# A change to a kernel

A Trainium2 kernel in raw Bass. Each change is traced through the code before it is run; then its result is given, and at the end why.

## The inputs

From the reference program:

~~~python
kernel_name = 'mk_adj_ffn_d1_adj_r2_2343b5'
~~~

The reference program's inputs, by name, type and shape:

~~~text
x: float32 [2048, 512]
adj: float32 [2048, 2048]
L0_gnn_W: float32 [8, 512, 64]
L0_gnn_a1: float32 [8, 64]
L0_gnn_a2: float32 [8, 64]
L0_gnn_W1: float32 [256, 512]
L0_gnn_b1: float32 [256]
L0_gnn_W2: float32 [128, 256]
L0_gnn_b2: float32 [128]
L0_gnn_W3: float32 [256, 128]
L0_gnn_b3: float32 [256]
L0_gnn_W4: float32 [512, 256]
L0_gnn_b4: float32 [512]
L0_ffn_gate_W: float32 [512, 8]
L0_ffn_gate_b: float32 [8]
L0_ffn_expert_W: float32 [8, 512, 512]
L0_ffn_expert_b: float32 [8, 512]
~~~

## The kernel

This version passes the check below. Parts that the changes do not touch are left out, as marked.

~~~python
from contextlib import ExitStack
import concourse.bass as bass
from concourse import mybir
ALU = mybir.AluOpType
ACT = mybir.ActivationFunctionType
AX = mybir.AxisListType
F32 = mybir.dt.float32
F32R = mybir.dt.float32r
BF16 = mybir.dt.bfloat16
RMAX = bass.bass_isa.ReduceOp.max
P = 128
N = 2048
F = 512
H = 8
D = 64
DX = D + 1
NT = N // P
KF = F // P
CH = 512
NC = N // CH
TC = CH // P
E = 8
# ... lines 23 to 26 left out
ALPHA = 0.2
LN_EPS = 1e-5
GATE_EPS = 1e-4
W_THRES = 0.1
TOPK = 2
NS = (TOPK * N + E * (P - 1)) // P
XR = 3
STEEP = float(2 ** 64)
def layer_kernel(nc, x, adj_t, w, a1, a2, w1, b1, w2, b2, w3, b3, w4, b4,
                 gate_w, gate_b, expert_w, expert_b, ident, head_pick, before, route, prefix, out):
    with ExitStack() as whole:
        def sb(stack, name, shape, dt=F32, side=None):
            return stack.enter_context(nc.sbuf_tensor(name, shape, dt, side=side))
        def ps(stack, name, shape, dt=F32):
# ... lines 41 to 47 stand in the diff
        xn2_d = nc.dram_tensor("xn2_d", (N, F), F32).ap()
        y_d = nc.dram_tensor("y_d", (NS * P, F), F32).ap()
        adj_tiles = adj_t.rearrange("(t p) i -> p t i", p=P)
        sums_kept = ExitStack()
        num = sb(sums_kept, "num", [P, NT, H, DX], side="right")
        colsum = sb(sums_kept, "colsum", [P, H, DX], side="right")
        attention = ExitStack()
        scale = sb(attention, "scale", [P, NT, H, 2])
        adj_bf = sb(attention, "adj_bf", [P, 2, NT, CH], BF16)
        steep_d = sb(attention, "steep_d", [P, NT, H])
        s_rows3 = sb(attention, "s_rows3", [96, N], BF16)
        pick = sb(attention, "pick", [96, H + 1, P], BF16)
        adj_in = sb(attention, "adj_in", [P, 2, CH])
        rows = adj_bf[0:2 * H, 1].rearrange("p t i -> p (t i)").bitcast(F32)[:, 0:N]
        with ExitStack() as st:
            xs = sb(st, "xs", [P, NT, F])
            xt_hi = sb(st, "xt_hi", [P, 2, KF, CH], F32R)
            xt_lo = sb(st, "xt_lo", [P, 2, KF, CH], F32R)
            xn = sb(st, "xn", [P, TC, F])
            adj_in2 = sb(st, "adj_in2", [P, 2, CH])
            w_raw = sb(st, "w_raw", [P, KF, F])
# ... lines 69 to 90 stand in the diff
            wh_done, wh_out, rows_done, rows_out = sem("wh_done"), sem("wh_out"), sem("rows_done"), sem("rows_out")
            ones_done = sem("ones_done")
# ... lines 93 to 107 stand in the diff
                        sp.dma_start((adj_in, adj_in2)[j % 2][:], adj_tiles[:, j * 2:(j + 1) * 2, 0:CH]).then_inc(a0_in[j % 2], 16)
                @block.gpsimd
                def _(pool):
                    pool.memset(half[:], -0.5).then_inc(half_done, 1)
                    pool.memset(eps[:], LN_EPS).then_inc(half_done, 1)
# ... lines 113 to 185 stand in the diff
                    def turn(k):
                        for u in range(TC):
                            pe.wait_ge(xn_done, k * TC + u + 1)
                            for f in range(KF):
                                mm = pe.transpose(p_x[:, f, u * P:(u + 1) * P],
# ... lines 191 to 224 stand in the diff
            dmax = sb(st, "dmax", [P, H])
            dtop = sb(st, "dtop", [P, H])
            ex = sb(st, "ex", [P, 2, NT, H])
            q = sb(st, "q", [P, NT, H])
# ... lines 229 to 256 stand in the diff
                    for t in range(NT):
                        mm = pe.transpose(p_sd[:, t, :], rows[:, t * P:(t + 1) * P], id_sb[0:2 * H, 0:2 * H])
                    mm.then_inc(sd_done, 1)
                    pe.wait_ge(ones_s, 1)
                    for t in range(NT):
                        mm = pe.matmul(p_cs[:], ones[:], num[:, t, :, 0:D], start=(t == 0), stop=(t == NT - 1))
                    mm.then_inc(cs_done, 1)
# ... lines 264 to 270 stand in the diff
                    dve.tensor_reduce(dmax[:], sd[:, :, H:2 * H].rearrange("p t h -> p h t"), AX.X, ALU.max).then_inc(dmax_done, 1)
                    dve.tensor_scalar(steep_d[:], sd[:, :, H:2 * H], STEEP, None, ALU.mult).then_inc(m_step, 1)
                    dve.wait_ge(dtop_done, 1)
                    top = dtop[:].rearrange("p (a h) -> p a h", a=1).broadcast_to([P, NT, H])
                    dve.tensor_tensor(ex[:, 0], sd[:, :, H:2 * H], top, ALU.subtract).then_inc(arg_done, 1)
                    dve.tensor_tensor(q[:], sd[:, :, 0:H], top, ALU.add).then_inc(m_step, 1)
                    dve.wait_ge(m_step, 2)
                    dve.scalar_tensor_tensor(m[:], q[:], ALPHA, q[:], ALU.mult, ALU.max).then_inc(m_step, 1)
# ... lines 279 to 304 stand in the diff
                def _(pool):
# ... lines 306 to 340 stand in the diff
            m1 = sb(st, "m1", [P, NG, JG, CH], BF16)
            m0 = sb(st, "m0", [P, RB, JG, CH], BF16)
            sums = sb(st, "sums", [P, 2, TC, 2, DX])
            fill = sb(st, "fill", [P, CH], BF16)
            empty = sb(st, "empty", [P, TC])
            mean = sb(st, "mean", [P, TC, DX])
            p_acc = ps(st, "p_acc", [P, TC, CH])
            p_s = ps(st, "p_s", [P, 2, CH])
            adj_in_s, conv_done = sem("adj_in_s"), sem("conv_done")
            s_ready, relu_done, m1_ready, m1_used, m0_ready = (
                sem("s_ready"), sem("relu_done"), sem("m1_ready"), sem("m1_used"), sem("m0_ready"))
            tiles_done, acc_read, sums_used, scaled, fill_s = (
                sem("tiles_done"), sem("acc_read"), sem("sums_used"), sem("scaled"), sem("fill_s"))
            DXX = 2 * PARTS * DX
            def heads(eng, body):
                with eng.Fori(0, NC // 2) as cc:
                    for cb in range(2):
                        with eng.Fori(0, H // 2) as hh:
                            for hb in range(2):
                                body((cc * 2 + cb) * H + hh * 2 + hb, cc * 2 + cb, hh * 2 + hb, hb, cb)
            with nc.Block() as block:
                @block.sync
                def _(sp):
                    for c in range(1, NC):
                        with sp.Fori(0, NT // 2) as j:
                            sp.wait_ge(conv_done, (c - 1) * (NT // 2) + 1 + j)
                            sp.dma_start(adj_in[:], adj_tiles[:, bass.ds(j * 2, 2), c * CH:(c + 1) * CH]).then_inc(adj_in_s, 16)
                @block.gpsimd
                def _(pool):
                    pool.sem_inc(conv_done, 1)
                    pool.sem_inc(sums_used, 3)
                    def scale_head(n, c, h, hb):
                        pool.wait_ge(acc_read, TC * n + 2 * TC)
                        pool.tensor_tensor(sums[:, hb], sums[:, hb],
                                           scale[:, c * TC:(c + 1) * TC, h, :].unsqueeze(3).broadcast_to([P, TC, 2, DX]),
                                           ALU.mult).then_inc(scaled, 1)
                        mine = num[:, c * TC:(c + 1) * TC, h, :]
                        pool.wait_ge(scaled, 4 * n + 1)
                        pool.tensor_tensor(mine, sums[:, hb, :, 0, :], sums[:, hb, :, 1, :], ALU.add).then_inc(sums_used, 1)
                        pool.wait_ge(sums_used, n + 4)
                        pool.tensor_scalar(empty[:], num[:, c * TC:(c + 1) * TC, h, D], 0.0, None, ALU.is_equal).then_inc(scaled, 1)
                        pool.wait_ge(scaled, 4 * n + 2)
                        pool.tensor_tensor(mean[:], colsum[:, h:h + 1, :].broadcast_to([P, TC, DX]),
                                           empty[:].unsqueeze(2).broadcast_to([P, TC, DX]), ALU.mult).then_inc(scaled, 1)
                        pool.wait_ge(scaled, 4 * n + 3)
                        pool.tensor_tensor(mine, mine, mean[:], ALU.add).then_inc(scaled, 1)
                    for c in range(NC):
                        if c >= 1 and c < NC - 1:
                            pool.wait_ge(m0_ready, c * H * NG + NG)
                        for h in range(H):
                            if c < NC - 1:
# ... lines 392 to 396 left out
                def _(act):
                    act.sem_inc(relu_done, 2 * NG * JG)
                    def body(n, c, h, hb, cb):
                        act.wait_ge(s_ready, n + 1)
                        for g in range(NG):
                            act.wait_ge(m1_used, n * NG + g + 1)
                            act.wait_ge(m0_ready, n * NG + g + 1)
                            for j in range(JG):
                                t = g * JG + j
                                act.activation(m1[:, g, j, :], p_s[:, hb, :], ACT.Relu, scale=STEEP,
                                               bias=steep_d[:, t, bass.ds(h, 1)]).then_inc(relu_done, 1)
                    heads(act, body)
                @block.vector
                def _(dve):
                    dve.sem_inc(m0_ready, NG)
                    dve.memset(fill[:], 0.0).then_inc(fill_s, 1)
                    def evacuate(n, hb):
                        dve.wait_ge(sums_used, n + 1)
                        for i in range(TC):
                            dve.wait_ge(tiles_done, n * HT + TC + i + 1)
                            dve.tensor_reduce(sums[:, 1 - hb, i], p_acc[:, i, 0:DXX].rearrange("p (m k d) -> p m d k", m=2, k=PARTS),
                                              AX.X, ALU.add).then_inc(acc_read, 1)
                    def body(n, c, h, hb, cb):
                        dve.wait_ge(conv_done, c * (NT // 2) + 1)
                        for g in range(NG):
                            edges = adj_bf[:, cb, g * JG:(g + 1) * JG, :]
                            dve.wait_ge(relu_done, (n * NG + g) * JG + (2 * NG + 1) * JG)
                            dve.tensor_tensor(m1[:, g], m1[:, g], edges, ALU.min).then_inc(m1_ready, 1)
                            dve.wait_ge(tiles_done, (n * NG + g) * TC + TC)
                            dve.wait_ge(m1_ready, n * NG + g + 1)
                            dve.tensor_tensor(m0[:, g % RB], edges, m1[:, g], ALU.subtract).then_inc(m0_ready, 1)
                            if g == 0:
                                evacuate(n, hb)
                    heads(dve, body)
                    evacuate(NC * H, 0)
                @block.tensor
# ... lines 433 to 442 stand in the diff
                                pe.wait_ge(relu_done, n * NG * JG + 2 * NG * JG)
                                pe.matmul(p_s[:, 1 - hb, :], pick[:, bass.ds(h + 1, 1), :].rearrange("p a c -> p (a c)"),
                                          s_rows3[:, bass.ds(c * CH, CH)], start=True, stop=True).then_inc(s_ready, 1)
                            pe.wait_ge(m1_ready, n * NG + g + 1)
                            for i in range(TC):
                                if g == 0:
                                    pe.wait_ge(acc_read, n * TC + i + 1)
                                for j in range(JG):
                                    mm = pe.matmul(p_acc[:, i, 0:DXX // 2], m1[:, g, j, i * P:(i + 1) * P],
                                                   uv[:, g * JG + j, bass.ds(h, 1), 0].rearrange("p a k d -> p (a k d)"),
                                                   start=(g == 0 and j == 0), stop=False, skip_group_check=True)
                            mm.then_inc(m1_used, 1)
                            pe.wait_ge(m0_ready, n * NG + g + 1 + NG)
                            for i in range(TC):
                                for j in range(JG):
                                    mm = pe.matmul(p_acc[:, i, DXX // 2:DXX], m0[:, g % RB, j, i * P:(i + 1) * P],
                                                   uv[:, g * JG + j, bass.ds(h, 1), 1].rearrange("p a k d -> p (a k d)"),
                                                   start=False, stop=(g == NG - 1 and j == JG - 1), skip_group_check=True)
                                mm.then_inc(tiles_done, 1)
# ... lines 462 to 464 left out
        x2 = sb(late, "x2", [P, NT, F])
# ... lines 466 to 471 left out
        ew_raw = sb(raw_kept, "ew_raw", [P, E, KF, F])
        ew_in, small_in, xn2_out = sem("ew_in"), sem("small_in"), sem("xn2_out")
        with ExitStack() as st:
            layers = [("w1", w1, F, F1), ("w2", w2, F1, F2), ("w3", w3, F2, F3), ("w4", w4, F3, F), ("gate", gate_w, F, E)]
# ... lines 476 to 479 left out
            b4_sb = sb(st, "b4_sb", [P, F])
            h_sb = sb(st, "h_sb", [P, TC, F])
            e_sb = sb(st, "e_sb", [P, TC, F])
            et_hi = sb(st, "et_hi", [P, KF, CH], F32R)
            et_lo = sb(st, "et_lo", [P, KF, CH], F32R)
            y_f = sb(st, "y_f", [P, 2, CH])
            y_hi = sb(st, "y_hi", [P, 2, CH], F32R)
            y_lo = sb(st, "y_lo", [P, 2, CH], F32R)
            rden = sb(st, "rden", [P, TC, H])
            stats = sb(st, "stats2", [P, TC, 6])
            mv = sb(st, "mv2", [P, TC, 2])
            rstd = sb(st, "rstd2", [P, TC])
            half = sb(st, "half2", [P, TC])
            eps = sb(st, "eps2", [P, TC])
            p_t = ps(st, "p_t", [P, KF, CH])
            p_m = ps(st, "p_m", [P, 4, CH])
            raw_in = [sem(f"raw_in{i}") for i in range(5)]
            b_in, raw_hi, raw_lo = sem("b_in"), sem("raw_hi"), sem("raw_lo")
            xb_in = [sem(f"xb_in{c}") for c in range(NC)]
            half_s, h_step, exp_s = sem("half_s"), sem("h_step"), sem("exp_s")
            turned, e_hi, e_lo = sem("turned"), sem("e_hi"), sem("e_lo")
            mm_done, y_act, y_cut = sem("mm_done"), sem("y_act"), sem("y_cut")
            xb_s, x2_s, stat_s, mean_s, var_s, rstd_s = (
                sem("xb_s"), sem("x2_s"), sem("stat_s"), sem("mean_s"), sem("var_s"), sem("rstd_s"))
            xn2_s, turned2, n_hi, n_lo, g_done, g_out = (
                sem("xn2_s"), sem("turned2"), sem("n_hi"), sem("n_lo"), sem("g_done"), sem("g_out"))
# ... lines 506 to 510 left out
            def spare(c):
                return num[:, c * TC:(c + 1) * TC].rearrange("p t h d -> p (t h d)")[:, 0:TC * F].rearrange("p (t f) -> p t f", f=F)
            def steps(stage_parts):
                for k in range(NC + 2):
                    for lag, part in stage_parts:
                        if 0 <= k - lag < NC:
                            part(k - lag)
            with nc.Block() as block:
                @block.sync
                def _(sp):
                    for i, (name, src, k, m_) in enumerate(layers):
# ... lines 522 to 528 left out
                    def load(c):
                        sp.wait_ge(h_step, c * 5 + 2)
                        sp.dma_start(spare(c), x_tiles[:, c * TC:(c + 1) * TC, :]).then_inc(xb_in[c], 16)
                        for e in range(c * E // NC, (c + 1) * E // NC):
                            sp.dma_start(ew_raw[:, e], expert_w[e].rearrange("(k p) f -> p k f", p=P)).then_inc(ew_in, 16)
# ... lines 534 to 536 left out
                    steps([(0, load), (2, store_norm)])
                @block.gpsimd
                def _(pool):
                    pool.memset(half[:], -0.5).then_inc(half_s, 1)
                    pool.memset(eps[:], LN_EPS).then_inc(half_s, 1)
                    pool.wait_ge(b_in, 64)
                    pool.wait_ge(half_s, 2)
                    def residual(c):
                        pool.wait_ge(xb_in[c], 16)
                        pool.tensor_tensor(spare(c), spare(c), b4_sb[:].unsqueeze(1).broadcast_to([P, TC, F]), ALU.add).then_inc(xb_s, 1)
                    def deviation(c):
                        pool.wait_ge(mean_s, TC * (c + 1))
                        pool.tensor_tensor(rstd[:], mv[:, :, 1], eps[:], ALU.add).then_inc(var_s, 1)
                        pool.wait_ge(var_s, c + 1)
                        pool.tensor_tensor(rstd[:], rstd[:], half[:], ALU.pow).then_inc(rstd_s, 1)
                    steps([(0, residual), (1, deviation)])
                @block.vector
                def _(dve):
                    for i, (name, src, k, m_) in enumerate(layers):
                        dve.wait_ge(raw_hi, i + 1)
                        dve.tensor_tensor(cut[name][1][:], raw[name], cut[name][0][:].bitcast(F32), ALU.subtract).then_inc(raw_lo, 1)
                    def heads_out(c):
                        mine = num[:, c * TC:(c + 1) * TC]
                        dve.reciprocal(rden[:], mine[:, :, :, D]).then_inc(h_step, 1)
# ... lines 561 to 563 left out
                        dve.tensor_tensor(h_sb[:].rearrange("p t (h d) -> p t h d", h=H), mine[:, :, :, 0:D],
                                          rden[:].unsqueeze(3).broadcast_to([P, TC, H, D]), ALU.mult).then_inc(h_step, 1)
                        dve.wait_ge(h_step, c * 5 + 2)
                        dve.tensor_scalar(e_sb[:], h_sb[:], 0.0, None, ALU.min).then_inc(h_step, 1)
                    def elu(c):
                        dve.wait_ge(exp_s, c + 1)
                        dve.scalar_tensor_tensor(h_sb[:], h_sb[:], 0.0, e_sb[:], ALU.max, ALU.add).then_inc(h_step, 1)
                        dve.wait_ge(h_step, c * 5 + 4)
                        dve.tensor_scalar(h_sb[:], h_sb[:], -1.0, None, ALU.add).then_inc(h_step, 1)
                    def enc_lo(c):
                        for f in range(KF):
                            dve.wait_ge(e_hi, c * KF + f + 1)
                            dve.tensor_tensor(et_lo[:, f, :], p_t[:, f, :], et_hi[:, f, :].bitcast(F32), ALU.subtract).then_inc(e_lo, 1)
                    def hidden_lo(c, first, slots):
                        for n, slot in enumerate(slots, first):
                            dve.wait_ge(y_act, c * 10 + 2 * n + 2)
                            dve.tensor_tensor(y_lo[:, slot, :], y_f[:, slot, :], y_hi[:, slot, :].bitcast(F32), ALU.subtract).then_inc(y_cut, 1)
                    def layer_out(c):
                        dve.wait_ge(xb_s, c + 1)
                        for i in range(TC):
                            dve.wait_ge(mm_done, c * 9 + 6 + i)
                            dve.tensor_tensor(x2[:, c * TC + i, :], p_m[:, i, :], spare(c)[:, i, :], ALU.add).then_inc(x2_s, 1)
                        for i in range(TC):
                            dve.wait_ge(x2_s, c * TC + i + 1)
                            dve.bn_stats(stats[:, i, :], x2[:, c * TC + i, :]).then_inc(stat_s, 1)
                        for i in range(TC):
                            dve.wait_ge(stat_s, c * TC + i + 1)
                            dve.bn_aggr(mv[:, i, :], stats[:, i, :]).then_inc(mean_s, 1)
# ... lines 592 to 635 left out
                def _(pe):
                    pe.wait_ge(raw_lo, len(layers))
                    def product(dst, name, o, k, hi, lo):
                        w_h, w_l = cut[name]
                        for n, (l, r) in enumerate([(w_h, hi), (w_l, hi), (w_h, lo)]):
                            for f in range(k):
                                mm = pe.matmul(dst, l[:, f, o * P:(o + 1) * P], r[:, f, :], start=(n + f == 0), stop=(n == 2 and f == k - 1))
                        return mm
                    def turn(src, done):
                        for f in range(KF):
                            for i in range(TC):
                                mm = pe.transpose(p_t[:, f, i * P:(i + 1) * P], src[:, i, f * P:(f + 1) * P], id_sb[:])
                            mm.then_inc(done, 1)
# ... lines 649 to 668 left out
                    def layer4(c):
# ... lines 670 to 673 left out
                        for i in range(TC):
                            for n, (l, r) in enumerate([(y_hi, w_h), (y_hi, w_l), (y_lo, w_h)]):
                                for f in range(2):
                                    mm = pe.matmul(p_m[:, i, :], l[:, f, i * P:(i + 1) * P], r[:, f, :],
# ... lines 678 to 684 left out
                    def gate(c):
                        pe.wait_ge(n_lo, (c + 1) * KF)
                        w_h, w_l = cut["gate"]
                        for i in range(TC):
                            for n, (l, r) in enumerate([(et_hi, w_h), (et_hi, w_l), (et_lo, w_h)]):
                                for f in range(KF):
                                    mm = pe.matmul(p_m[:, 3, i * E:(i + 1) * E], l[:, f, i * P:(i + 1) * P], r[:, f, :],
# ... lines 692 to 696 left out
        with ExitStack() as st:
            ew_lo = sb(st, "ew_lo", [P, E, KF, F], F32R)
            ew_hi = sb(st, "ew_hi", [P, E, KF, F], F32R)
            xt_hi = sb(st, "xt_hi2", [P, XR, F], F32R)
            xt_lo = sb(st, "xt_lo2", [P, XR, F], F32R)
# ... lines 702 to 754 left out
            with nc.Block() as block:
# ... lines 756 to 790 left out
                def _(act):
                    act.wait_ge(ew_in, 16 * E)
                    def cut_hi(e):
                        act.activation(ew_hi[:, e], ew_raw[:, e], ACT.Copy).then_inc(ewhi_s, 1)
# ... lines 795 to 808 left out
                def _(dve):
# ... lines 810 to 814 left out
                    def cut_lo(e):
                        dve.wait_ge(ewhi_s, e + 1)
                        dve.tensor_tensor(ew_lo[:, e], ew_raw[:, e], ew_hi[:, e].bitcast(F32), ALU.subtract).then_inc(ewlo_s, 1)
# ... lines 818 to 891 left out
                    def lo(s, r):
# ... lines 893 to 913 left out
                def _(pe):
# ... lines 915 to 918 left out
                    for t in range(NT):
                        mm = pe.matmul(counts[:, t + 1:, :], prefix_sb[:, 1, :], sel_bf[:, t:t + 1, :].broadcast_to([P, NT - t, E]),
# ... lines 921 to 924 left out
                    for i in range(2 * NT):
                        mm = pe.matmul(p_r[:, 256:256 + 2 * NS], one_r[:, i, :], one_q[:, i].rearrange("p a s -> p (a s)"),
                                       start=(i == 0), stop=(i == 2 * NT - 1))
                    mm.then_inc(node_done, 1)
                    def turn(k, r):
                        pe.wait_ge(xg_in[r], k * 16 + 16)
                        for f in range(KF):
                            mm = pe.transpose(p_t[:, r, f * P:(f + 1) * P], xg[:, r, f * P:(f + 1) * P], id_sb[:])
                        mm.then_inc(turned3, 1)
                    def body(s, k, r, last):
# ... lines 935 to 939 left out
                        for f in range(KF):
                            hi, lo = xt_hi[:, r, f * P:(f + 1) * P], xt_lo[:, r, f * P:(f + 1) * P]
# ... lines 942 to 944 left out
                            mm = pe.matmul(p_y[:, r, :], lo, w_h, start=False, stop=(f == KF - 1))
# ... lines 946 to 991 left out
~~~

## The check

Each version is built for the chip and then run in the instruction-level simulator with its race detector on. The run must end, and the outputs must be finite and agree with the reference within bounds. A version can fail by a data race, a semaphore race, a deadlock, NaN or inf, wrong values, a read of memory that it has not written, or a refusal by the build. The simulator fills memory that was never written with NaN and refuses most reads of bytes that still belong to an earlier tile. The race detector takes semaphore waits and drains, with what follows from them, as order. Queue order serves between TensorE's matmuls and transposes, except in the row-tile case below; on another engine it does not order a compute instruction's write after an earlier compute instruction's read, whatever the distance. It also counts as data races, when nothing orders them, two engines on one PSUM bank and 32-partition quadrant, reads included; two matmuls from different row tiles of one tiling mode into one bank and quadrant; and two Pool instructions in which different Q7 cores both read or both write the same 16 partitions, the cores being counted from each operand's start partition. A wait on an engine's compute instruction covers its earlier compute instructions. Most reads of SBUF or PSUM bytes last written under another tensor's name are refused, padding included.

## Change 1, to the kernel above

~~~diff
--- before.py
+++ after.py
@@ -41,7 +41,6 @@
             return stack.enter_context(nc.psum_tensor(name, shape, dt))
         def sem(name):
             return whole.enter_context(nc.semaphore(name))
-        carried = sem("carried")
         id_sb = sb(whole, "id_sb", [P, P])
         x_tiles = x.rearrange("(t p) f -> p t f", p=P)
         out_tiles = out.rearrange("(t p) f -> p t f", p=P)
@@ -69,22 +68,26 @@
             w_hi = sb(st, "w_hi", [P, KF, F], F32R)
             w_lo = sb(st, "w_lo", [P, KF, F], F32R)
             a_in = sb(st, "a_in", [P, 2, F])
-            wa_prod = sb(st, "wa_prod", [P, KF, F])
+            wa_prod = sb(st, "wa_prod", [P, 2, KF, F])
             wa = sb(st, "wa", [P, KF, 2 * H])
             wa_hi = sb(st, "wa_hi", [P, KF, 2 * H], F32R)
             wa_lo = sb(st, "wa_lo", [P, KF, 2 * H], F32R)
-            stats = sb(st, "stats", [P, TC, 6])
-            mv = sb(st, "mv", [P, TC, 2])
-            rstd = sb(st, "rstd", [P, TC])
+            stats = sb(st, "stats", [P, NT, 6])
+            mv = sb(st, "mv", [P, NT, 2])
+            rstd = sb(st, "rstd", [P, NT])
             half = sb(st, "half", [P, TC])
             eps = sb(st, "eps", [P, TC])
+            rest = sb(st, "rest", [H, CH])
+            part2 = sb(st, "part2", [H, CH], BF16)
             p_x = ps(st, "p_x", [P, KF, CH])
             p_wh = ps(st, "p_wh", [P, 2, F])
             p_rows = ps(st, "p_rows", [2 * H, CH])
             id_in, w_in, a_in_s = sem("id_in"), sem("w_in"), sem("a_in_s")
-            x_in = [sem("x_in0"), sem("x_in1")]
+            x_in = [sem(f"x_in{k}") for k in range(NC)]
+            stat_done, zero_s, p1_s, rest_s, p2_s = sem("stat_done"), sem("zero_s"), sem("p1_s"), sem("rest_s"), sem("p2_s")
             a0_in, a0_read = [sem("a0_in0"), sem("a0_in1")], sem("a0_read")
             whi_done, wlo_done, wa_step, wa_cut = sem("whi_done"), sem("wlo_done"), sem("wa_step"), sem("wa_cut")
+            wa_sum = sem("wa_sum")
             half_done, var_done, mean_done, rstd_done, xn_done = (
                 sem("half_done"), sem("var_done"), sem("mean_done"), sem("rstd_done"), sem("xn_done"))
             xt_done, xhi_done, xlo_done = sem("xt_done"), sem("xhi_done"), sem("xlo_done")
@@ -93,15 +96,15 @@
             with nc.Block() as block:
                 @block.sync
                 def _(sp):
-                    for g in range(2):
-                        sp.dma_start(xs[:, g * TC:(g + 1) * TC, :], x_tiles[:, g * TC:(g + 1) * TC, :]).then_inc(x_in[g], 16)
+                    def load(k):
+                        sp.dma_start(xs[:, k * TC:(k + 1) * TC, :], x_tiles[:, k * TC:(k + 1) * TC, :]).then_inc(x_in[k], 16)
+                    load(0)
+                    sp.dma_start(w_raw[:], w.rearrange("(k p) c -> p k c", p=P)).then_inc(w_in, 16)
                     sp.dma_start(id_sb[:], ident).then_inc(id_in, 16)
-                    sp.dma_start(w_raw[:], w.rearrange("(k p) c -> p k c", p=P)).then_inc(w_in, 16)
                     sp.dma_start(a_in[:, 0, :], a1.partition_broadcast(P)).then_inc(a_in_s, 16)
                     sp.dma_start(a_in[:, 1, :], a2.partition_broadcast(P)).then_inc(a_in_s, 16)
-                    for g in range(2, NC):
-                        sp.wait_ge(x_in[g % 2], 16)
-                        sp.dma_start(xs[:, g * TC:(g + 1) * TC, :], x_tiles[:, g * TC:(g + 1) * TC, :]).then_inc(x_in[g % 2], 16)
+                    for k in range(1, NC):
+                        load(k)
                     for j in range(NT // 2):
                         if j >= 2:
                             sp.wait_ge(a0_read, j - 1)
@@ -113,73 +116,120 @@
                     pool.memset(num[:, :, :, D:DX], 1.0).then_inc(ones_done, 1)
                     pool.memset(colsum[:, :, D:DX], float(N)).then_inc(ones_done, 1)
                     pool.wait_ge(half_done, 2)
-                    def group(k):
+                    def deviation(k):
+                        mine = rstd[:, k * TC:(k + 1) * TC]
                         pool.wait_ge(mean_done, TC * (k + 1))
-                        pool.tensor_tensor(rstd[:], mv[:, :, 1], eps[:], ALU.add).then_inc(var_done, 1)
+                        pool.tensor_tensor(mine, mv[:, k * TC:(k + 1) * TC, 1], eps[:], ALU.add).then_inc(var_done, 1)
                         pool.wait_ge(var_done, k + 1)
-                        pool.tensor_tensor(rstd[:], rstd[:], half[:], ALU.pow).then_inc(rstd_done, 1)
-                    with pool.Fori(0, NC) as k:
-                        group(k)
+                        pool.tensor_tensor(mine, mine, half[:], ALU.pow).then_inc(rstd_done, 1)
+                    deviation(0)
+                    pool.wait_ge(w_in, 16)
+                    pool.wait_ge(a_in_s, 32)
+                    for i in range(2):
+                        pool.tensor_tensor(wa_prod[:, i], w_raw[:], a_in[:, i:i + 1, :].broadcast_to([P, KF, F]), ALU.mult).then_inc(wa_step, 1)
+                        if i == 0:
+                            deviation(1)
+                    for k in range(2, NC):
+                        deviation(k)
                     for j in range(NT // 2):
                         pool.wait_ge(a0_in[j % 2], 16 * (j // 2 + 1))
                         pool.tensor_scalar(adj_bf[:, 0, j * 2:(j + 1) * 2, :], (adj_in, adj_in2)[j % 2][:], 0.0, None, ALU.is_gt).then_inc(a0_read, 1)
                 @block.vector
                 def _(dve):
-                    def group(gg, b):
-                        k = gg * 2 + b
-                        dve.wait_ge(x_in[b], 16 * (gg + 1))
-                        dve.sem_inc(carried, 1)
+                    def statistics(k):
+                        dve.wait_ge(x_in[k], 16)
+                        tiles = range(k * TC, (k + 1) * TC)
+                        for t in tiles:
+                            dve.bn_stats(stats[:, t, :], xs[:, t, :]).then_inc(stat_done, 1)
+                        for t in tiles:
+                            dve.wait_ge(stat_done, t + 1)
+                            dve.bn_aggr(mv[:, t, :], stats[:, t, :]).then_inc(mean_done, 1)
+                    def normalise(k):
+                        dve.wait_ge(rstd_done, k + 1)
+                        if k:
+                            dve.wait_ge(xt_done, k * KF)
                         for u in range(TC):
-                            dve.bn_stats(stats[:, u, :], xs[:, bass.ds(k * TC + u, 1), :].rearrange("p a f -> p (a f)")).then_inc(wa_step, 1)
-                        for u in range(TC):
-                            dve.wait_ge(wa_step, k * TC + u + 5)
-                            dve.sem_inc(carried, 1)
-                            dve.bn_aggr(mv[:, u, :], stats[:, u, :]).then_inc(mean_done, 1)
-                        dve.wait_ge(rstd_done, k + 1)
-                        for u in range(TC):
-                            xv = xs[:, bass.ds(k * TC + u, 1), :].rearrange("p a f -> p (a f)")
-                            dve.tensor_scalar(xn[:, u, :], xv, mv[:, u, 0:1], rstd[:, u:u + 1], ALU.subtract, ALU.mult).then_inc(xn_done, 1)
+                            t = k * TC + u
+                            dve.tensor_scalar(xn[:, u, :], xs[:, t, :], mv[:, t, 0:1], rstd[:, t:t + 1], ALU.subtract, ALU.mult).then_inc(xn_done, 1)
+                    def cut_lo(k):
                         for f in range(KF):
                             dve.wait_ge(xhi_done, k * KF + f + 1)
-                            dve.tensor_tensor(xt_lo[:, b, f, :], p_x[:, f, :], xt_hi[:, b, f, :].bitcast(F32),
+                            dve.tensor_tensor(xt_lo[:, k % 2, f, :], p_x[:, f, :], xt_hi[:, k % 2, f, :].bitcast(F32),
                                               ALU.subtract).then_inc(xlo_done, 1)
-                    dve.wait_ge(w_in, 16)
-                    dve.wait_ge(a_in_s, 32)
-                    for i in range(2):
-                        if i:
-                            dve.wait_ge(wa_step, 2)
-                        dve.tensor_tensor(wa_prod[:], w_raw[:], a_in[:, i:i + 1, :].broadcast_to([P, KF, F]),
-                                          ALU.mult).then_inc(wa_step, 1)
-                        dve.wait_ge(wa_step, 2 * i + 1)
-                        dve.tensor_reduce(wa[:, :, i * H:(i + 1) * H], wa_prod[:].rearrange("p k (h d) -> p k h d", h=H),
-                                          AX.X, ALU.add).then_inc(wa_step, 1)
+                    def logit_weight(i):
+                        dve.wait_ge(wa_step, i + 1)
+                        dve.tensor_reduce(wa[:, :, i * H:(i + 1) * H], wa_prod[:, i].rearrange("p k (h d) -> p k h d", h=H),
+                                          AX.X, ALU.add).then_inc(wa_sum, 1)
+                    def cut_rows(k):
+                        here = slice(k * CH, (k + 1) * CH)
+                        dve.wait_ge(p1_s, k + 1)
+                        if k:
+                            dve.wait_ge(rest_s, 4 * k)
+                        dve.tensor_tensor(rest[:], rows[0:H, here], s_rows3[0:H, here], ALU.subtract).then_inc(rest_s, 1)
+                        dve.wait_ge(rest_s, 4 * k + 1)
+                        if k:
+                            dve.wait_ge(p2_s, k)
+                        dve.tensor_copy(part2[:], rest[:]).then_inc(rest_s, 1)
+                        dve.wait_ge(rest_s, 4 * k + 2)
+                        dve.tensor_tensor(rest[:], rest[:], part2[:], ALU.subtract).then_inc(rest_s, 1)
+                        dve.wait_ge(rest_s, 4 * k + 3)
+                        dve.tensor_copy(s_rows3[64:64 + H, here], rest[:]).then_inc(rest_s, 1)
+                    dve.memzero(s_rows3[:].bitcast(mybir.dt.uint32)).then_inc(zero_s, 1)
+                    statistics(0)
+                    normalise(0)
                     dve.wait_ge(whi_done, 1)
                     dve.tensor_tensor(w_lo[:], w_raw[:], w_hi[:].bitcast(F32), ALU.subtract).then_inc(wlo_done, 1)
-                    dve.wait_ge(wa_step, 4)
+                    cut_lo(0)
+                    statistics(1)
+                    logit_weight(0)
+                    normalise(1)
+                    logit_weight(1)
+                    dve.wait_ge(wa_sum, 2)
                     dve.tensor_copy(wa_hi[:], wa[:]).then_inc(wa_cut, 1)
                     dve.wait_ge(wa_cut, 1)
                     dve.tensor_tensor(wa_lo[:], wa[:], wa_hi[:].bitcast(F32), ALU.subtract).then_inc(wa_cut, 1)
-                    with dve.Fori(0, NC // 2) as gg:
-                        for b in range(2):
-                            group(gg, b)
+                    statistics(2)
+                    for k in range(1, NC):
+                        cut_lo(k)
+                        if k + 1 < NC:
+                            normalise(k + 1)
+                        if k + 2 < NC:
+                            statistics(k + 2)
+                        cut_rows(k - 1)
+                    cut_rows(NC - 1)
                 @block.scalar
                 def _(act):
                     act.wait_ge(w_in, 16)
                     act.activation(w_hi[:], w_raw[:], ACT.Copy).then_inc(whi_done, 1)
-                    def group(gg, b):
-                        k = gg * 2 + b
+                    def cut_hi(k):
                         for f in range(KF):
                             act.wait_ge(xt_done, k * KF + f + 1)
-                            act.activation(xt_hi[:, b, f, :], p_x[:, f, :], ACT.Copy).then_inc(xhi_done, 1)
+                            act.activation(xt_hi[:, k % 2, f, :], p_x[:, f, :], ACT.Copy).then_inc(xhi_done, 1)
+                    def wh_copy(k, tiles):
+                        for u in tiles:
+                            t = k * TC + u
+                            act.wait_ge(wh_done, t + 1)
+                            act.activation(num[:, t, :, 0:D], p_wh[:, u % 2, :].rearrange("p (h d) -> p h d", h=H), ACT.Copy).then_inc(wh_out, 1)
+                    def rows_copy(k):
+                        here = slice(k * CH, (k + 1) * CH)
                         act.wait_ge(rows_done, k + 1)
-                        act.activation(rows[:, bass.ds(k * CH, CH)], p_rows[:], ACT.Copy).then_inc(rows_out, 1)
-                        for u in range(TC):
-                            act.wait_ge(wh_done, k * TC + u + 1)
-                            act.activation(num[:, bass.ds(k * TC + u, 1), :, 0:D].rearrange("p a h d -> p (a h) d"),
-                                           p_wh[:, u % 2, :].rearrange("p (h d) -> p h d", h=H), ACT.Copy).then_inc(wh_out, 1)
-                    with act.Fori(0, NC // 2) as gg:
-                        for b in range(2):
-                            group(gg, b)
+                        act.activation(rows[:, here], p_rows[:], ACT.Copy).then_inc(rows_out, 1)
+                        act.wait_ge(rows_out, k + 1)
+                        act.activation(s_rows3[0:H, here], rows[0:H, here], ACT.Copy).then_inc(p1_s, 1)
+                    def second_part(k):
+                        act.wait_ge(rest_s, 4 * k + 2)
+                        act.activation(s_rows3[32:32 + H, k * CH:(k + 1) * CH], part2[:], ACT.Copy).then_inc(p2_s, 1)
+                    cut_hi(0)
+                    act.wait_ge(zero_s, 1)
+                    for k in range(NC):
+                        wh_copy(k, (0, 1))
+                        if k + 1 < NC:
+                            cut_hi(k + 1)
+                        wh_copy(k, (2, 3))
+                        if k:
+                            second_part(k - 1)
+                        rows_copy(k)
+                    second_part(NC - 1)
                 @block.tensor
                 def _(pe):
                     pe.wait_ge(id_in, 16)
@@ -191,34 +241,34 @@
                                                   xn[:, u, f * P:(f + 1) * P], id_sb[:])
                                 if u == TC - 1:
                                     mm.then_inc(xt_done, 1)
-                    def products(k, b, first):
-                        pe.wait_ge(xlo_done, (k + 1) * KF)
-                        if not first:
-                            pe.wait_ge(rows_out, k)
-                        for n, (l, r) in enumerate([(wa_hi, xt_hi), (wa_hi, xt_lo), (wa_lo, xt_hi)]):
-                            for f in range(KF):
-                                mm = pe.matmul(p_rows[:], l[:, f, :], r[:, b, f, :], start=(n + f == 0), stop=(n == 2 and f == KF - 1))
-                        mm.then_inc(rows_done, 1)
-                        for u in range(TC):
-                            if not (first and u < 2):
+                    def wh(k, tiles):
+                        for u in tiles:
+                            if k * TC + u >= 2:
                                 pe.wait_ge(wh_out, k * TC + u - 1)
                             for f in range(KF):
-                                hi, lo = (t[:, b, f, u * P:(u + 1) * P] for t in (xt_hi, xt_lo))
+                                hi, lo = (t[:, k % 2, f, u * P:(u + 1) * P] for t in (xt_hi, xt_lo))
                                 pe.matmul(p_wh[:, u % 2, :], hi, w_hi[:, f, :], start=(f == 0), stop=False)
                                 pe.matmul(p_wh[:, u % 2, :], hi, w_lo[:, f, :], start=False, stop=False)
                                 mm = pe.matmul(p_wh[:, u % 2, :], lo, w_hi[:, f, :], start=False, stop=(f == KF - 1))
                             mm.then_inc(wh_done, 1)
+                    def logits(k):
+                        if k:
+                            pe.wait_ge(rows_out, k)
+                        for n, (l, r) in enumerate([(wa_hi, xt_hi), (wa_hi, xt_lo), (wa_lo, xt_hi)]):
+                            for f in range(KF):
+                                mm = pe.matmul(p_rows[:], l[:, f, :], r[:, k % 2, f, :], start=(n + f == 0), stop=(n == 2 and f == KF - 1))
+                        mm.then_inc(rows_done, 1)
                     turn(0)
                     pe.wait_ge(wlo_done, 1)
-                    pe.wait_ge(wa_cut, 2)
-                    products(0, 0, True)
-                    pe.wait_ge(xlo_done, KF)
-                    turn(1)
-                    products(1, 1, False)
-                    with pe.Fori(1, NC // 2) as gg:
-                        for b in range(2):
-                            turn(gg * 2 + b)
-                            products(gg * 2 + b, b, False)
+                    for k in range(NC):
+                        pe.wait_ge(xlo_done, (k + 1) * KF)
+                        wh(k, (0, 1))
+                        if k + 1 < NC:
+                            turn(k + 1)
+                        wh(k, (2, 3))
+                        if k == 0:
+                            pe.wait_ge(wa_cut, 2)
+                        logits(k)
         uv = sb(attention, "uv", [P, NT, H, 2, PARTS, DX], BF16)
         with ExitStack() as st:
             sd = sb(st, "sd", [P, NT, 2 * H])
@@ -229,28 +279,33 @@
             m = sb(st, "m", [P, NT, H])
             arg = sb(st, "arg", [P, NT, H, 2])
             ones = sb(st, "ones", [P, P])
-            part2 = sb(st, "part2", [H, N], BF16)
             pick_in = sb(st, "pick_in", [96, (H + 1) * P])
-            wgt = sb(st, "wgt", [P, 2, 2, H, DX])
+            wgt = sb(st, "wgt", [P, 2, 2, 2, H, DX])
             p_sd = ps(st, "p_sd", [P, NT, 2 * H])
             p_cs = ps(st, "p_cs", [P, F])
             sd_done, sd_out, dmax_done, dtop_done = sem("sd_done"), sem("sd_out"), sem("dmax_done"), sem("dtop_done")
             arg_done, m_step, ex_done, scale_done = sem("arg_done"), sem("m_step"), sem("ex_done"), sem("scale_done")
-            rest_s, p1_s, p2_s, zero_s, pick_s, pickb_s = (sem("rest_s"), sem("p1_s"), sem("p2_s"), sem("zero_s"),
-                                                          sem("pick_s"), sem("pickb_s"))
+            pick_s, pickb_s = sem("pick_s"), sem("pickb_s")
             shift_s = sem("shift_s")
             ones_s, cs_done, cs_out = sem("ones_s"), sem("cs_done"), sem("cs_out")
             wgt_done, cut1, rest1, cut2, cut3 = sem("wgt_done"), sem("cut1"), sem("rest1"), sem("cut2"), sem("cut3")
+            def part(t, s, i):
+                return uv[:, bass.ds(t, 1), :, s, i, :].rearrange("p a h d -> p (a h) d")
+            def skewed(eng, ahead_of, behind):
+                ahead_of(0, 0)
+                with eng.Fori(0, NT // 2 - 1) as tt:
+                    for b in range(2):
+                        ahead_of(tt * 2 + b + 1, 1 - b)
+                        behind(tt * 2 + b, b)
+                ahead_of(NT - 1, 1)
+                behind(NT - 2, 0)
+                behind(NT - 1, 1)
             with nc.Block() as block:
                 @block.sync
                 def _(sp):
                     sp.dma_start(pick_in[:], head_pick).then_inc(pick_s, 16)
-                    sp.wait_ge(p1_s, 1)
-                    sp.dma_start(s_rows3[H:H + 1, 0:N - CH], s_rows3[0:1, CH:N]).then_inc(shift_s, 16)
-                    sp.wait_ge(p2_s, 1)
-                    sp.dma_start(s_rows3[32 + H:33 + H, 0:N - CH], s_rows3[32:33, CH:N]).then_inc(shift_s, 16)
-                    sp.wait_ge(rest_s, 4)
-                    sp.dma_start(s_rows3[64 + H:65 + H, 0:N - CH], s_rows3[64:65, CH:N]).then_inc(shift_s, 16)
+                    for q in range(0, 96, 32):
+                        sp.dma_start(s_rows3[q + H:q + H + 1, 0:N - CH], s_rows3[q:q + 1, CH:N]).then_inc(shift_s, 16)
                     sp.wait_ge(shift_s, 48)
                 @block.tensor
                 def _(pe):
@@ -264,7 +319,6 @@
                 @block.vector
                 def _(dve):
                     dve.memset(ones[:], 1.0).then_inc(ones_s, 1)
-                    dve.memzero(s_rows3[:].bitcast(mybir.dt.uint32)).then_inc(zero_s, 1)
                     dve.wait_ge(sd_done, 1)
                     dve.tensor_copy(sd[:], p_sd[:]).then_inc(sd_out, 1)
                     dve.wait_ge(sd_out, 1)
@@ -279,26 +333,18 @@
                     dve.wait_ge(m_step, 3)
                     dve.tensor_tensor(arg[:, :, :, 0], q[:], m[:], ALU.subtract).then_inc(m_step, 1)
                     dve.scalar_tensor_tensor(arg[:, :, :, 1], q[:], ALPHA, m[:], ALU.mult, ALU.subtract).then_inc(m_step, 1)
-                    dve.sem_inc(rest1, 2)
-                    dve.sem_inc(cut3, 2)
-                    with dve.Fori(0, NT) as t:
+                    dve.sem_inc(rest1, 4)
+                    dve.sem_inc(cut3, 4)
+                    def rest_of(t, b):
                         for s in range(2):
                             dve.wait_ge(cut1, 2 * t + s + 1)
                             dve.wait_ge(cut3, 2 * t + s + 1)
-                            first = uv[:, bass.ds(t, 1), :, s, 0, :].rearrange("p a h d -> p (a h) d")
-                            dve.tensor_tensor(wgt[:, 1, s], wgt[:, 0, s], first, ALU.subtract).then_inc(rest1, 1)
+                            dve.tensor_tensor(wgt[:, b, 1, s], wgt[:, b, 0, s], part(t, s, 0), ALU.subtract).then_inc(rest1, 1)
+                    def third_of(t, b):
                         for s in range(2):
                             dve.wait_ge(cut2, 2 * t + s + 1)
-                            second, third = (uv[:, bass.ds(t, 1), :, s, i, :].rearrange("p a h d -> p (a h) d") for i in (1, 2))
-                            dve.tensor_tensor(third, wgt[:, 1, s], second, ALU.subtract).then_inc(cut3, 1)
-                    dve.wait_ge(p1_s, 1)
-                    dve.tensor_tensor(rows[0:H, :], rows[0:H, :], s_rows3[0:H, :], ALU.subtract).then_inc(rest_s, 1)
-                    dve.wait_ge(rest_s, 1)
-                    dve.tensor_copy(part2[:], rows[0:H, :]).then_inc(rest_s, 1)
-                    dve.wait_ge(rest_s, 2)
-                    dve.tensor_tensor(rows[0:H, :], rows[0:H, :], part2[:], ALU.subtract).then_inc(rest_s, 1)
-                    dve.wait_ge(rest_s, 3)
-                    dve.tensor_copy(s_rows3[64:64 + H, :], rows[0:H, :]).then_inc(rest_s, 1)
+                            dve.tensor_tensor(part(t, s, 2), wgt[:, b, 1, s], part(t, s, 1), ALU.subtract).then_inc(cut3, 1)
+                    skewed(dve, rest_of, third_of)
                     dve.wait_ge(cs_done, 1)
                     dve.tensor_copy(colsum[:, :, 0:D], p_cs[:].rearrange("p (h d) -> p h d", h=H)).then_inc(cs_out, 1)
                 @block.gpsimd
@@ -306,35 +352,33 @@
                     pool.wait_ge(dmax_done, 1)
                     pool.partition_all_reduce(dtop[:], dmax[:], P, RMAX).then_inc(dtop_done, 1)
                     pool.wait_ge(ex_done, 2)
-                    with pool.Fori(0, NT) as t:
-                        for s in range(2):
-                            pool.wait_ge(rest1, 2 * t + s + 1)
-                            pool.tensor_tensor(wgt[:, 0, s], num[:, bass.ds(t, 1), :, :].rearrange("p a h d -> p (a h) d"),
-                                               ex[:, s, bass.ds(t, 1), :].rearrange("p a h -> p (a h)").unsqueeze(2).broadcast_to([P, H, DX]),
-                                               ALU.mult).then_inc(wgt_done, 1)
+                    with pool.Fori(0, NT // 2) as tt:
+                        for b in range(2):
+                            for s in range(2):
+                                t = tt * 2 + b
+                                pool.wait_ge(rest1, 2 * t + s + 1)
+                                pool.tensor_tensor(wgt[:, b, 0, s], num[:, bass.ds(t, 1), :, :].rearrange("p a h d -> p (a h) d"),
+                                                   ex[:, s, bass.ds(t, 1), :].rearrange("p a h -> p (a h)").unsqueeze(2).broadcast_to([P, H, DX]),
+                                                   ALU.mult).then_inc(wgt_done, 1)
                 @block.scalar
                 def _(act):
-                    act.wait_ge(zero_s, 1)
-                    act.activation(s_rows3[0:H, :], rows[0:H, :], ACT.Copy).then_inc(p1_s, 1)
                     act.wait_ge(arg_done, 1)
                     act.activation(ex[:, 1], ex[:, 0], ACT.Exp, scale=ALPHA).then_inc(ex_done, 1)
                     act.wait_ge(ex_done, 1)
                     act.activation(ex[:, 0], ex[:, 0], ACT.Exp).then_inc(ex_done, 1)
                     act.wait_ge(m_step, 5)
                     act.activation(scale[:], arg[:], ACT.Exp).then_inc(scale_done, 1)
-                    with act.Fori(0, NT) as t:
+                    def first_of(t, b):
                         for s in range(2):
                             act.wait_ge(wgt_done, 2 * t + s + 1)
-                            act.activation(uv[:, bass.ds(t, 1), :, s, 0, :].rearrange("p a h d -> p (a h) d"),
-                                           wgt[:, 0, s], ACT.Copy).then_inc(cut1, 1)
+                            act.activation(part(t, s, 0), wgt[:, b, 0, s], ACT.Copy).then_inc(cut1, 1)
+                    def second_of(t, b):
                         for s in range(2):
-                            act.wait_ge(rest1, 2 * t + s + 3)
-                            act.activation(uv[:, bass.ds(t, 1), :, s, 1, :].rearrange("p a h d -> p (a h) d"),
-                                           wgt[:, 1, s], ACT.Copy).then_inc(cut2, 1)
+                            act.wait_ge(rest1, 2 * t + s + 5)
+                            act.activation(part(t, s, 1), wgt[:, b, 1, s], ACT.Copy).then_inc(cut2, 1)
+                    skewed(act, first_of, second_of)
                     act.wait_ge(pick_s, 16)
                     act.activation(pick[:], pick_in[:].rearrange("p (h c) -> p h c", h=H), ACT.Copy).then_inc(pickb_s, 1)
-                    act.wait_ge(rest_s, 2)
-                    act.activation(s_rows3[32:32 + H, :], part2[:], ACT.Copy).then_inc(p2_s, 1)
         RB = 2
         HT = NG * TC
         with ExitStack() as st:
@@ -433,10 +477,10 @@
                 def _(pe):
                     pe.sem_inc(m1_used, NG)
                     pe.sem_inc(tiles_done, TC)
+                    pe.matmul(p_s[:, 0, :], pick[:, 0, :], s_rows3[:, 0:CH], start=True, stop=True).then_inc(s_ready, 1)
                     pe.wait_ge(fill_s, 1)
                     for i in range(TC):
                         pe.matmul(p_acc[:, i, :], fill[:, 0:P], fill[:], start=True, stop=True).then_inc(tiles_done, 1)
-                    pe.matmul(p_s[:, 0, :], pick[:, 0, :], s_rows3[:, 0:CH], start=True, stop=True).then_inc(s_ready, 1)
                     def body(n, c, h, hb, cb):
                         for g in range(NG):
                             if g == 1:
~~~

### Trace

1. The diff, in order.
- `carried` goes.
- `wa_prod` gets 2 slots. `stats`, `mv` and `rstd` grow to NT. `rest` is new, and `part2` moves up and shrinks to [H, CH]. `x_in` becomes four semaphores. `stat_done` and `wa_sum` are new. `zero_s`, `p1_s`, `rest_s` and `p2_s` move up.
- Sync: load order changes.
- Pool: takes the `wa_prod` products and works on `rstd` slices.
- DVE: split into `statistics`, `normalise`, `cut_lo`, `cut_rows`, with the `s_rows3` memzero.
- ACT: split into `cut_hi`, `wh_copy`, `rows_copy`, `second_part`.
- PE: `turn(k+1)` sits inside `wh(k)`.
- Second block: `wgt` double-buffered, `skewed` loops, three shift DMAs without waits.
- Third block: the first `p_s` matmul moves before the fills.

2. Space, first stage, in bytes per partition.
- `id_sb` 512; `num` 33280; `colsum` 2080.
- Attention: 1024+32768+512+4096+2304+4096 = 44800.
- `st`: `xs` 32768, `xt_hi`/`xt_lo` 32768, `xn` 8192, `adj_in2` 4096, `w_raw`/`w_hi`/`w_lo` 24576, `a_in` 4096, `wa_prod` 16384, the `wa` trio 768, `stats` to `eps` 608, `rest` 2048, `part2` 1024. That is 127328.
- Total 208000, against about 208 KiB (the Trainium skill's SBUF page: 224 less 16 KiB). It fits with about 4800 left, more than rounding of the small tiles takes.

3. Space, second stage, taking PARTS as 3 from the parts 0, 1, 2 written. `uv` is 99840. `wgt` is 16640, `pick_in` 4608, the others shown about 4700. With 80672 carried, the sum is near 206400, under the limit. PSUM in the first stage stays 4+2+1 banks.

4. Are inputs ready? `x_in[k]` takes one DMA each and `statistics(k)` waits 16. Pool waits `w_in` 16 and `a_in_s` 32 before `wa_prod`. The DVE no longer waits `w_in` before `w_lo`, but it waits `whi_done` 1, and ACT waited `w_in` 16 before that instruction. The order follows through.

5. Statistics. Tile t waits `stat_done` t+1, and the order of calls is 0,1,2,3, so counts match tiles. `deviation(k)` waits `mean_done` 4(k+1): 4, 8, 12, 16. The in-place pow waits `var_done` k+1. `normalise(k)` waits `rstd_done` k+1, which carries `mean_done` and so the DVE's own `mv` writes. Slots are per tile, leaving no reuse.

6. Is `xn` overwritten early? `normalise(1)` waits `xt_done` 4, `normalise(3)` waits 12. `turn` increments at u=3 for each f, so 4k means all of `turn(k-1)`. Closed.

7. `p_x` and the two `xt` slots. PE waits `xlo_done` 4(k+1) before `wh(k)` and `turn(k+1)`, so both readers of `p_x` for k are done. `cut_hi(2)` writes slot 0, last read by `logits(0)`; it waits `xt_done` 9, from `turn(2)`, later than `logits(0)` in PE's order. The Trainium skill's tensor page has matmuls complete in program order. `cut_lo(2)` waits `xhi_done` 9 and inherits this. ACT and DVE take a bank in turn through `xhi_done`, and PE is by then in another bank.

8. `p_wh`: tile t waits `wh_out` t-1, so tile 2 waits 1 and tile 15 waits 14, exactly the copy of t-2. `p_rows`: `logits(k)` waits `rows_out` k. `rows` occupies the first 8192 bytes of `adj_bf` slot 1, while Pool writes slot 0; disjoint.

9. Row parts. The memzero covers all 96 partitions before ACT passes `zero_s` 1. For k=0, ACT writes `rows`, waits `rows_out` 1, writes `s_rows3[0:8]`, raises `p1_s`. DVE's subtract waits `p1_s` 1, and the next three waits are `rest_s` 1, 2, 3. For k=1: `rest_s` 4 frees `rest`, `p2_s` 1 frees `part2` from ACT. For k=3: 12, 13, 14, 15 and `p2_s` 3. `second_part(k)` waits 4k+2, the completed `part2`. DVE's write to partitions 64:72 follows the memzero through `p1_s`. All reads have written bytes, and two-input operands start at partition 0.

10. Can this ring stall? DVE reaches `logit_weight(0)` after `statistics(1)`; Pool has made product 0 before waiting in `deviation(1)`. `normalise(1)` needs only `deviation(1)`. `wa_cut` 2 comes before PE's `logits(0)`. At loop k=1 DVE runs `cut_lo(1)`, `normalise(2)`, `statistics(3)`, then `cut_rows(0)` on `p1_s` 1. ACT gives that in `rows_copy(0)`, after `cut_hi(1)`, whose `turn(1)` needed only `normalise(1)`.

11. Middle and last trips. ACT's `second_part(0)` follows `cut_hi(2)` and waits `rest_s` 2. DVE reaches it after `normalise(2)`, with no need of later ACT work. `cut_rows(1)` needs `p1_s` 2 and `p2_s` 1, both given in ACT's k=1 trip. At the end `cut_rows(2)` feeds `second_part(2)`, then `rows_copy(3)`, `cut_rows(3)`, `second_part(3)`. No cycle.

12. `skewed` indices. tt=0 gives ahead 1 slot 1, behind 0 slot 0, ahead 2 slot 0, behind 1 slot 1. tt=6 gives ahead 13, behind 12, ahead 14, behind 13; the tail gives ahead 15, behind 14 and 15. Every t once, slot t mod 2.

13. `wgt` reuse. `rest_of(t)` brings `rest1` to 4+2t+s+1. Pool at t waits 2t+s+1, which is `rest_of(t-2)`, itself after ACT's `cut1`. For t=2, s=0: 5, the first real increment. `second_of(t)` waits 2t+s+5, its own t. `rest_of(t)` waits `cut3` 2t+s+1, which is `third_of(t-2)`, after `cut2`, so ACT's read of slot 1 is over too. For t=15, s=1: `rest1` wait 32 against final 36. `rest_of(t+1)` needs `third_of(t-1)`, already issued, so no stall.

14. Shift DMAs: do they need the removed waits? Their sources are now written in the first block. That block boundary already orders one engine's writes before another's use: PE in the second block transposes `rows` written by ACT, and storage freed at the end of the stage is reused there. Destinations 8, 40, 72 are touched by nothing else in the block; the zero tail comes from the memzero. The wait for 48 is the full count of three.

15. The moved `p_s` matmul reads `pick` and `s_rows3` from the earlier block and writes its own bank. Did `s_ready` 1 stand in for the fills? `evacuate(0)` waits `tiles_done` 5 to 8, the four fills themselves, so no.

16. Weighing: no fault found. `carried` has no printed use left; unprinted lines cannot be judged. The riskiest new access is Pool's write to `wgt[:, b, 0, s]` against the reads of t-2, closed by `pool.wait_ge(rest1, 2 * t + s + 1)` with the preset of 4. The tight SBUF sum still fits. The forecast is a pass.

Verdict before the run: it passes the check (chance of passing: 88 in 100).

### Result

The version passed the check.

## Why change 1 passed

A near version failed with a data race:

~~~text
RaceCondition: Single-core race (core 0)
WRITE(rest) without proper synchronization with prior op READ(rest) which is DVE instruction #62, but this WRITE is only synchronized with DVE instructions through #61.
Prior Instruction I-222 : DVE TensorCopy wait:S[rest_s]>=3 out=[dt.bfloat16@s_rows3_set+131072:[[2048, 8], [1, 512]]] in=[dt.float32@rest_set:[[512, 8], [1, 512]]]  update:S[rest_s]++1
Current Instruction I-238 : DVE TensorTensor wait:S[p1_s]>=2 out=[dt.float32@rest_set:[[512, 8], [1, 512]]] in=[dt.float32@adj_bf_set+4608:[[8192, 8], [1, 512]], dt.bfloat16@s_rows3_set+512:[[2048, 8], [1, 512]]] op=AluOpType.subtract  update:S[rest_s]++1
~~~

From that version to this one:

~~~diff
--- before.py
+++ after.py
@@ -164,4 +164,6 @@
                         here = slice(k * CH, (k + 1) * CH)
                         dve.wait_ge(p1_s, k + 1)
+                        if k:
+                            dve.wait_ge(rest_s, 4 * k)
                         dve.tensor_tensor(rest[:], rows[0:H, here], s_rows3[0:H, here], ALU.subtract).then_inc(rest_s, 1)
                         dve.wait_ge(rest_s, 4 * k + 1)
~~~

The easiest place to break was the reuse of `rest` from one `cut_rows` call to the next. The last `dve.tensor_copy(s_rows3[64:64 + H, here], rest[:])` of call k-1 reads `rest`, and the first subtract of call k overwrites it. Both are DVE instructions, and by the checker's rule queue order there does not put a write after an earlier read. Each call raises `rest_s` four times, so `dve.wait_ge(rest_s, 4 * k)` asks for 4, 8 and 12, which includes that copy.

The near version lacks just this guarded wait. Its message names the pair: the copy with `rest_s`>=3 reading `rest` (#62), and the k=1 subtract with `p1_s`>=2 writing it. `p1_s` 2 cannot help: before it ACT waited `rest_s` 2 in `second_part(0)`, which covers only the copy into `part2`. DVE's own wait for 3 reaches the in-place subtract, likely the #61 of the message.

The other reuses close too: `part2` by `p2_s` k for ACT's read and the DVE's own `rest_s` waits for its in-place subtract, `wgt` by the presets of 4 with `rest1` and `cut3`, and `xn` by `xt_done` 4k. The checker's order rule decides the near case. Whether the chip would be harmed there is not run.

The trace in hindsight. Step 9 decided it: "`rest_s` 4 frees `rest`" is exactly the line the near version lacks. Step 10 has two false claims. "`normalise(1)` needs only `deviation(1)`": it also waits `xt_done` 4. "`turn(1)` needed only `normalise(1)`": PE also passed `wlo_done` 1 and `xlo_done` 4 before it. Neither makes a cycle, since `turn(0)`, `w_lo` and `cut_lo(0)` come earlier.

Step 14 inferred order across blocks from how the kernel uses them, and step 3 inferred PARTS; the pass settles both for the simulator. The sums 208000 and about 206400 recount correctly. Step 16 ranked the `wgt` write as riskiest; the near run shows `rest` was at least as exposed.

To carry over. When a whole-row computation is cut into chunks that share a scratch buffer on one Vector queue, check that a wait or an explicit drain puts the first write of each chunk after the last read of the previous one; of the Vector queue's own earlier work, a wait on another engine's semaphore covers only what that engine had waited for, with what follows from those waits.
